# A change to a kernel

A Trainium2 kernel in raw Bass. Each change is traced through the code before it is run; then its result is given, and at the end why.

## The inputs

The reference program's inputs, by name, type and shape:

~~~text
x: float32 [4, 512, 256]
ctx_1024: float32 [4, 1024, 256]
mask_1x1xSxS2_ik0: int32 [1, 1, 512, 1024]
L0_attn_w_qkv: float32 [256, 3072]
L0_attn_w_o: float32 [1024, 256]
L0_attn_log_p: float32 [16, 1, 1]
L0_attn_log_a: float32 [16, 1, 1]
L0_attn_w1: float32 [32, 32]
L0_attn_b1: float32 [32]
L0_attn_w2: float32 [32, 16]
L0_attn_b2: float32 [16]
L0_xattn_Wq: float32 [256, 256]
L0_xattn_Wk: float32 [256, 256]
L0_xattn_Wv: float32 [256, 256]
L0_xattn_Wo: float32 [256, 256]
L0_xattn_bo: float32 [256]
L0_ffn_Wq: float32 [256, 512]
L0_ffn_Wk: float32 [256, 512]
L0_ffn_Ws: float32 [256, 40]
L0_ffn_Wd: float32 [256, 40]
L0_ffn_Wv: float32 [5, 256, 64]
L0_ffn_Wo: float32 [5, 64, 256]
L1_attn_W_qkv: float32 [768, 256]
L1_attn_W_o: float32 [256, 256]
L1_xattn_w_q: float32 [256, 256]
L1_xattn_b_q: float32 [256]
L1_xattn_w_k: float32 [256, 256]
L1_xattn_b_k: float32 [256]
L1_xattn_w_v: float32 [256, 256]
L1_xattn_b_v: float32 [256]
L1_xattn_w_o: float32 [256, 256]
L1_xattn_b_o: float32 [256]
L1_ffn_gate_w: float32 [32, 256]
L1_ffn_gate_bias: float32 [32]
L1_ffn_w_gate: float32 [32, 128, 256]
L1_ffn_w_up: float32 [32, 128, 256]
L1_ffn_w_down: float32 [32, 256, 128]
L1_ffn_sh_gate: float32 [256, 256]
L1_ffn_sh_up: float32 [256, 256]
L1_ffn_sh_down: float32 [256, 256]
~~~

## The kernel

This version passes the check below. Parts that the changes do not touch are left out, as marked.

~~~python
import itertools
import numpy as np
import concourse.bass as bass
from concourse import mybir
from contextlib import ExitStack
F32 = mybir.dt.float32
BF16 = mybir.dt.bfloat16
I32 = mybir.dt.int32
ALU = mybir.AluOpType
ACT = mybir.ActivationFunctionType
AX = mybir.AxisListType
P = 128
B, S, DM = 4, 512, 256
NI = S // P
KD = DM // P
CTX = 1024
BANK = 512
NEG = -1e30
MASKED = -float(2 ** 30)
STAGES = "ABCDEF"
def rope_half_tables():
    d = 64
    inv = (1.0 / 10000.0 ** (np.arange(0, d, 2, dtype=np.float32) / np.float32(d))).astype(np.float32)
    ang = np.outer(np.arange(S, dtype=np.float32), inv).astype(np.float32).T
    cos, sin = np.cos(ang.astype(np.float64)), np.sin(ang.astype(np.float64))
    return np.tile(cos, (4, 1)).astype(np.float32), np.tile(sin, (4, 1)).astype(np.float32)
def rope_pair_tables():
    d = 16
    inv = (np.float32(10000.0) ** (np.arange(0, d, 2, dtype=np.float32) / np.float32(d))).astype(np.float32)
    ang = (np.arange(S, dtype=np.float32)[:, None] / inv[None, :]).astype(np.float32)
    ang = np.repeat(ang, 2, axis=1).T
    cos, sin = np.cos(ang.astype(np.float64)), np.sin(ang.astype(np.float64))
    sin[0::2] = -sin[0::2]
    return np.repeat(cos, 8, axis=0).astype(np.float32), np.repeat(sin, 8, axis=0).astype(np.float32)
class Chain:
    def __init__(self, eng, sem):
        self.eng, self.sem, self.n = eng, sem, 0
    def link(self, ins):
        self.n += 1
        ins.then_inc(self.sem, 1)
        self.eng.wait_ge(self.sem, self.n)
def clear_all(eng, sems):
    nums = sorted({s.num for s in sems})
    firsts = [n for n in nums if n - 1 not in nums]
    lasts = [n for n in nums if n + 1 not in nums]
    for a, b in zip(firsts, lasts):
        eng.sem_clear(range(a, b + 1))
class Steps:
    def __init__(self, eng, bars, clears):
        self.eng, self.bars, self.clears, self.k = eng, bars, clears, 0
    def end(self):
        k = self.k % 3
        self.k += 1
        self.eng.drain().then_inc(self.bars[k], 1)
        self.eng.wait_ge(self.bars[k], 5)
        if self.clears:
            self.eng.sem_clear(self.bars[(k - 1) % 3])
    def end_round(self, sems=()):
        self.end()
        if self.clears:
            clear_all(self.eng, sems)
        self.end()
        while self.k % 3:
            self.end()
class Attn16:
    def __init__(self, name, nk, causal, masked, rope, cross):
        self.name, self.nk, self.causal, self.masked, self.rope, self.cross = name, nk, causal, masked, rope, cross
        self.nj = nk // P
        self.halves = nk // BANK
# ... lines 70 to 81 stand in the diff
        if causal:
            self.s_tiles = [(i, 0, (i + 1) * P) for i in range(NI)]
            self.units = [[j] for j in range(self.nj)]
        else:
            self.s_tiles = [(i, f * BANK, BANK) for i in range(NI) for f in range(self.halves)]
            self.units = [[2 * u, 2 * u + 1] for u in range(self.nj // 2)]
        self.half = self.nj // 2
        self.steps = 4 * self.nj + self.half
        self.ns = len(self.s_tiles)
        self.slots, self.slots_to = self.slot_order()
        self.tile_slot = {x[1:]: k for k, x in enumerate(self.slots) if x[0] == "s"}
        self.den_slot = {x[1]: k for k, x in enumerate(self.slots) if x[0] == "den"}
        self.norm_slot = {x[1]: k for k, x in enumerate(self.slots) if x[0] == "norm"}
    def bank(self, e):
        return 2 + e % 4 if self.cross else self.step * e % 6
    def pairs_at(self, t):
        out = []
        if t < 4 * self.nj:
            out.append((2 * (t // self.nj), t % self.nj))
        if t >= self.half:
            out.append((2 * ((t - self.half) // self.nj) + 1, (t - self.half) % self.nj))
        return out
    def first_step(self, m):
        return m * self.half
    def turn(self, t):
        return sum(len(self.pairs_at(x)) for x in range(t))
    def slot_order(self):
        ns, lead = self.ns, 4
        rate = 2 * ns // self.half
        tiles = [("s", h, e) for h in range(NH) for e in range(ns)]
        order, ends, at = list(tiles[:2 * ns + lead]), [], 2 * ns + lead
        ends.append(len(order))
        for t in range(self.steps + 3):
            g, r = divmod(t - self.half - self.nj - 1, self.nj)
            if 0 <= g < 4 and r == 0:
                order.append(("den", g))
            order += tiles[at:at + rate]
            at += rate
            g, r = divmod(t - self.half - self.nj - 2, self.nj)
            if 0 <= g < 4 and r == 0:
                order.append(("norm", g))
            ends.append(len(order))
        return order, ends
    def rows_after(self, t):
        def ready(t):
            return sum(self.tile_slot[h, self.ns - 1] < self.slots_to[t] for h in range(NH)) if t >= 0 else 0
        return range(ready(t - 1) if t > 0 else 0, ready(t))
NH = 16
HD = 16
NE, NSH = 32, 2
WARM_LN, WARM_T, WARM_STACK = 22, 6, 22
NRING = 6
CB = Attn16("B", CTX, False, False, False, True)
CD = Attn16("D", S, True, False, True, False)
CE = Attn16("E", CTX, False, True, False, True)
# ... lines 137 to 144 stand in the diff
def decoder(nc, io, out, rounds=B):
    ctx = ExitStack()
    with ctx:
        def sb(name, shape, dt=F32):
            return ctx.enter_context(nc.sbuf_tensor(name, shape, dt))
        def sem(name):
            s = ctx.enter_context(nc.semaphore(name))
            counting.append(s)
            return s
        counting = []
        x = sb("x", [P, NI, DM])
        xn = sb("xn", [P, NI, DM])
        xnT = sb("xnT", [P, KD, S])
        ctxT = sb("ctxT", [P, KD, CTX])
        ident = sb("ident", [P, P])
        identb = sb("identb", [P, P], BF16)
        caus = sb("caus", [P, P], BF16)
        causT = sb("causT", [P, P], BF16)
        selden = sb("selden", [P, P])
        mneg = sb("mneg", [P, NI, CTX], BF16)
        mnegT = sb("mnegT", [P, CTX // P, S], BF16)
        live = sb("live", [P, S])
        livec = sb("livec", [P, NI])
        half = sb("half", [P, NI])
        st6 = sb("st6", [P, NI, 6])
        mv = sb("mv", [P, NI, 2])
        rstd = sb("rstd", [P, NI])
        rt = sb("rt", [P, NI])
        cosD = sb("cosD", [P, S])
        sinD = sb("sinD", [P, S])
        boB = sb("boB", [P, DM])
        bvE = sb("bvE", [P, DM])
        boE = sb("boE", [P, DM])
        ones = sb("ones_row", [1, P])
        bqE = sb("bqE", [P, 2])
        bkE = sb("bkE", [P, 2])
        tri = sb("tri", [P, 8, 8])
        selE = sb("selE", [96, NE, P], BF16)
        gateW = sb("gateW", [P, KD, NE])
        gateB = sb("gateB", [P, NE])
        rank5 = sb("rank5", [P, 5])
        NWIN = 632
        biasA = sb("biasA", [P, NWIN])
        kerA = sb("kerA", [P, NWIN])
        w1A = sb("w1A", [P, 2, 64])
        w2A = sb("w2A", [P, 32])
        b1A = sb("b1A", [P, 1])
        cosA = sb("cosA", [P, S])
        sinA = sb("sinA", [P, S])
        WCOLS = 3712
        wbuf = sb("wbuf", [P, 2, WCOLS])
        ps = ctx.enter_context(nc.psum_tensor("ps", [P, 8, BANK], F32))
        bars = [ctx.enter_context(nc.semaphore(f"phase{k}")) for k in range(3)]
        setup_loaded = ctx.enter_context(nc.semaphore("setup_loaded"))
        setup_dve = ctx.enter_context(nc.semaphore("setup_dve"))
        setup_pool_sem = ctx.enter_context(nc.semaphore("setup_pool"))
        setup_pe_sem = ctx.enter_context(nc.semaphore("setup_pe"))
        setup_act = ctx.enter_context(nc.semaphore("setup_act"))
        ctx_loaded = sem("ctx_loaded")
        x_stored = ctx.enter_context(nc.semaphore("x_stored"))
        dve_chain = sem("dve_chain")
        pool_chain = sem("pool_chain")
        ln_var = sem("ln_var")
        ln_pow = sem("ln_pow")
        ln_xn = sem("ln_xn")
        ln_tr = sem("ln_tr")
        ln_T = sem("ln_T")
        next_var = sem("next_var")
        next_pow = sem("next_pow")
        next_xn = sem("next_xn")
        next_tr = sem("next_tr")
        next_T = sem("next_T")
        w_loaded = {s: sem(f"w_loaded_{s}") for s in "BCDE"}
# ... lines 218 to 224 stand in the diff
            with ExitStack() as inner:
                return fn(lambda name, shape, dt=F32: inner.enter_context(nc.sbuf_tensor(name, shape, dt)))
        NVAL = 4
        def attn16_mem(sb2):
            m = {}
            m["QS"] = sb2("QS", [P, NH, S], BF16)
            m["KS"] = sb2("KS", [P, NH, CTX], BF16)
            m["VP"] = sb2("VP", [P, CTX // P, NH, 32])
            m["mx"] = sb2("mx", [P, 2, NI, 2])
            m["nm"] = sb2("nm", [P, NI])
            m["nr"] = sb2("nr", [P, NI])
            m["nmp"] = sb2("nmp", [P, 2, NI, 3], BF16)
            m["rq"] = sb2("rq", [P, NI, 4])
            m["rqs"] = sb2("rqs", [P, NI, 4, 32])
            m.update(scope(lambda sb3: dict(QP=sb3("QP", [P, 3, 2, S], BF16), KP=sb3("KP", [P, 3, 2, CTX], BF16),
                                            val=sb3("val", [P, NVAL, BANK]), rope=sb3("rope", [P, BANK]), rest=sb3("rest", [P, BANK]))))
            m["OT"] = sb2("OT", [P, 4, S])
            m["ON"] = sb2("ON", [P, 4, S])
            sb2("parts_end", [P, 512])
# ... lines 244 to 251 stand in the diff
        def W(stage, first, cols):
            return wbuf[:, slot_of[stage], first:first + cols]
        def ln_stats(ch, rows, var):
            for i in range(NI):
                last = nc.vector.bn_stats(out=st6[:, i, :], in_=rows[:, i, :])
            ch.link(last)
            for i in range(NI):
                last = nc.vector.bn_aggr(out=mv[:, i, :], in_=st6[:, i, :])
            ch.link(last)
            nc.vector.tensor_scalar(mv[:, :, 1], mv[:, :, 1], 1e-5, None, ALU.add).then_inc(var, 1)
        def ln_scaled(dve, ch, rows, powered, n, done):
            dve.wait_ge(powered, n + 1)
            ch.link(nc.vector.tensor_tensor(rt[:, :], rstd[:, :], rstd[:, :], ALU.mult))
            ch.link(nc.vector.tensor_tensor(rt[:, :], rt[:, :], mv[:, :, 1], ALU.mult))
            ch.link(nc.vector.tensor_scalar(rt[:, :], rt[:, :], -0.5, 1.5, ALU.mult, ALU.add))
            ch.link(nc.vector.tensor_tensor(rstd[:, :], rstd[:, :], rt[:, :], ALU.mult))
            for i in range(NI):
                nc.vector.tensor_scalar(xn[:, i, :], rows[:, i, :], mv[:, i, 0:1], rstd[:, i:i + 1],
                                        ALU.subtract, ALU.mult).then_inc(done, 1)
        def ln_dve(dve, ch, n):
            ln_stats(ch, x, ln_var)
            ln_scaled(dve, ch, x, ln_pow, n, ln_xn)
        def ln_pool(pool, n):
            pool.wait_ge(ln_var, n + 1)
            nc.gpsimd.tensor_tensor(rstd[:, :], mv[:, :, 1], half[:, :], ALU.pow).then_inc(ln_pow, 1)
        xnTA = wbuf[:, 0, 2560:2560 + KD * S].rearrange("p (k c) -> p k c", k=KD)
        def next_pool(pool):
            pool.wait_ge(next_var, 1)
            nc.gpsimd.tensor_tensor(rstd[:, :], mv[:, :, 1], half[:, :], ALU.pow).then_inc(next_pow, 1)
        def next_pe(pe, k, bank):
            pe.wait_ge(next_xn, NI)
            for i in range(NI):
                last = nc.tensor.transpose(ps[:, bank, i * P:(i + 1) * P], xn[:, i, k * P:(k + 1) * P], ident[:, :])
            last.then_inc(next_tr, 1)
        def next_act(act, k, bank):
            act.wait_ge(next_tr, k + 1)
            nc.scalar.activation(xnTA[:, k, :], ps[:, bank, :], ACT.Copy).then_inc(next_T, 1)
        def keep_warm(count, bank=7):
            for _ in range(count):
                nc.tensor.matmul(ps[:, bank, :], identb[:, :], mneg[:, 0, 0:BANK], start=True, stop=True)
        def ln_pe(pe, n):
            for i in range(NI):
                pe.wait_ge(ln_xn, NI * n + i + 1)
                for k in range(KD):
                    last = nc.tensor.transpose(ps[:, k, i * P:(i + 1) * P], xn[:, i, k * P:(k + 1) * P], ident[:, :])
            last.then_inc(ln_tr, 1)
        def ln_act(act, n):
            act.wait_ge(ln_tr, n + 1)
            for k in range(KD):
                last = nc.scalar.activation(xnT[:, k, :], ps[:, k, :], ACT.Copy)
            last.then_inc(ln_T, 1)
# ... lines 303 to 332 stand in the diff
            nc.gpsimd.memset(vp[:, :, HD:HD + 1], 1.0).then_inc(sm[c.name, "v_zero"], 1)
        def a16_pe(pe, c, n):
            m = M16
            g = lambda s: sm[c.name, s]
            src = ctxT if c.cross else xnT
            nw = 4 if c.rope else 2
            wq, wk = 0, (2 if c.rope else 1) * KD * DM
            wv = nw * KD * DM
            wo = wv + KD * DM
            pe.wait_ge(w_loaded[c.name], 16)
            if c.cross:
                pe.wait_ge(ctx_loaded, 16)
            def project(e):
                kind, t, f = c.tiles[e]
                if e >= c.banks_deep:
                    pe.wait_ge(g("val"), e - c.banks_deep + 1)
                for v in range(c.step):
                    base = (wq if kind == "q" else wk) + v * KD * DM
                    for k in range(KD):
                        rhs = xnT[:, k, :] if kind == "q" else src[:, k, f * BANK:(f + 1) * BANK]
                        last = nc.tensor.matmul(ps[:, c.bank(e) + v, :], W(c.name, base + k * DM + t * P, P), rhs,
                                                start=(k == 0), stop=(k == KD - 1))
                last.then_inc(g("proj"), 1)
            def values(j):
                if j >= 2:
                    pe.wait_ge(g("v_up"), j - 1)
                for e in range(2):
                    jt = 2 * j + e
                    o = ps[:, 6 + j % 2, e * DM:(e + 1) * DM]
                    for k in range(KD):
                        last = nc.tensor.matmul(o, src[:, k, jt * P:(jt + 1) * P],
                                                W(c.name, wv + k * DM, DM), start=(k == 0), stop=(k == KD - 1 and not c.masked))
                    if c.masked:
                        last = nc.tensor.matmul(o, ones[:, :], bvE[0:1, :], start=False, stop=True)
                last.then_inc(g("v_mm"), 1)
            if c.cross:
                for e in range(4):
                    project(e)
                ln_pe(pe, n)
                values(0)
                pe.wait_ge(ln_T, n + 1)
                for e in (4, 5):
                    project(e)
            else:
                keep_warm(WARM_LN)
                ln_pe(pe, n)
                keep_warm(WARM_T)
                pe.wait_ge(ln_T, n + 1)
                for e in range(4):
                    project(e)
                values(0)
            for j in range(1, c.nj // 2):
                values(j)
            pe.wait_ge(g("v_up"), c.nj // 2)
            pe.wait_ge(g("val"), len(c.tiles))
            keep_warm(WARM_STACK)
            plain = not (c.causal or c.masked)
# ... lines 390 to 396 stand in the diff
                                        start=True, stop=not c.causal)
                if c.causal:
                    last = nc.tensor.matmul(ps[:, k % 2, i * P:(i + 1) * P], identb[:, :], caus[:, :], start=False, stop=True)
                last.then_inc(g("slot_mm"), 1)
            def den_turned(k):
                gq = c.slots[k][1]
                pe.wait_ge(g("o_up"), 2 * gq + 2)
                for i in range(NI):
                    last = nc.tensor.matmul(ps[:, k % 2, 4 * i:4 * i + 4], m["OT"][:, gq, i * P:(i + 1) * P], selden[:, :].rearrange("p (a b) -> p a b", a=4)[:, :, 0],
                                            start=True, stop=True)
                last.then_inc(g("slot_mm"), 1)
            def inverse_spread(k):
                gq = c.slots[k][1]
                pe.wait_ge(g("recip"), gq + 1)
                for i in range(NI):
                    last = nc.tensor.matmul(ps[:, k % 2, i * P:(i + 1) * P], m["rqs"][:, i, :, :].rearrange("p e d -> p (e d)"), ident[:, :],
                                            start=True, stop=True)
                last.then_inc(g("slot_mm"), 1)
            def fill(first, end):
                for k in range(first, end):
                    if k >= 2:
                        pe.wait_ge(g("slot_free"), k - 1)
                    if c.slots[k][0] == "s":
                        scores(k)
                    elif c.slots[k][0] == "den":
                        den_turned(k)
                    else:
                        inverse_spread(k)
            def max_row(h):
                pe.wait_ge(g("m_parts"), h + 1)
                if h:
                    pe.wait_ge(g("m_row"), h)
                for i in range(NI):
                    last = nc.tensor.matmul(ps[KR:KST, 7, i * P:(i + 1) * P], m["nmp"][:, h % 2, i, :], identb[:, :],
                                            start=True, stop=True)
                last.then_inc(g("m_mm"), 1)
            def scores_t(t, x):
                k = c.turn(t) + x
                mp, j = c.pairs_at(t)[x]
                if k == 0:
                    pe.wait_ge(g("k_ones"), 16)
                if j == 0:
                    pe.wait_ge(g("m_row"), 2 * mp + 2)
                if k >= 2:
                    pe.wait_ge(g("exp"), k - 1)
                q0 = j * P if c.causal else 0
                for e in range(2):
                    o = ps[:, 2 + 2 * (k % 2) + e, 0:S - q0]
                    h = 2 * mp + e
                    last = nc.tensor.matmul(o, m["KS"][0:KST, h, j * P:(j + 1) * P], m["QS"][0:KST, h, q0:S],
                                            start=True, stop=plain)
                    if c.causal:
                        last = nc.tensor.matmul(o[:, 0:P], identb[:, :], causT[:, :], start=False, stop=True)
                    if c.masked:
                        last = nc.tensor.matmul(o, identb[:, :], mnegT[:, j, :], start=False, stop=True)
                last.then_inc(g("st_mm"), 1)
            def weighted(t):
                pe.wait_ge(g("exp"), c.turn(t + 1))
                for mp, j in c.pairs_at(t):
                    if j == 0 and mp >= 2:
                        pe.wait_ge(g("o_up"), mp - 1)
                    q0 = j * P if c.causal else 0
                    for e in range(2):
                        h = 2 * mp + e
                        r = 32 * (h % 4)
                        last = nc.tensor.matmul(ps[r:r + 32, 6, q0:S], m["VP"][:, j, h, :], m["PT"][:, mp % 2, j % 2, e, 0:S - q0],
                                                start=(j == 0), stop=(j == c.nj - 1), tile_position=(0, r))
                last.then_inc(g("pv"), 1)
            fill(0, c.slots_to[0])
            for h in c.rows_after(0):
                max_row(h)
            for t in range(c.steps):
                scores_t(t, 0)
                mid = (c.slots_to[t] + c.slots_to[t + 1]) // 2
                fill(c.slots_to[t], mid)
                if t:
                    for h in c.rows_after(t):
                        max_row(h)
                if len(c.pairs_at(t)) == 2:
                    scores_t(t, 1)
                fill(mid, c.slots_to[t + 1])
                if t:
                    weighted(t - 1)
            weighted(c.steps - 1)
            fill(c.slots_to[c.steps], c.slots_to[-1])
            for i in range(NI):
                pe.wait_ge(g("slot_free"), c.norm_slot[2] + 1)
                for q in range(3):
                    nc.tensor.matmul(ps[:, Y_BANKS[i], 0:DM], m["ON"][:, q, i * P:(i + 1) * P],
                                     W(c.name, wo + q * DM, DM), start=(q == 0), stop=False)
            for i in range(NI):
                pe.wait_ge(g("slot_free"), c.norm_slot[3] + 1)
                nc.tensor.matmul(ps[:, Y_BANKS[i], 0:DM], m["ON"][:, 3, i * P:(i + 1) * P],
                                 W(c.name, wo + 3 * DM, DM), start=False, stop=True).then_inc(g("y_mm"), 1)
        def a16_act(act, c, n):
            m = M16
            g = lambda s: sm[c.name, s]
            def val(e):
                kind, t, f = c.tiles[e]
                act.wait_ge(g("proj"), e + 1)
                if e >= NVAL:
                    act.wait_ge(g("split"), e - NVAL + 1)
                o = m["val"][:, e % NVAL, :]
                if c.masked:
                    nc.scalar.activation(o, ps[:, c.bank(e), :], ACT.Identity, bias=(bqE if kind == "q" else bkE)[:, t:t + 1]).then_inc(g("val"), 1)
                else:
                    nc.scalar.activation(o, ps[:, c.bank(e), :], ACT.Copy).then_inc(g("val"), 1)
            def values(j):
                act.wait_ge(g("v_mm"), j + 1)
                nc.scalar.activation(m["VP"][:, 2 * j:2 * j + 2, :, 0:HD],
                                     ps[:, 6 + j % 2, :].rearrange("p (j h d) -> p j h d", j=2, d=HD), ACT.Copy).then_inc(g("v_up"), 1)
            if c.cross:
                for e in range(4):
                    val(e)
            ln_act(act, n)
            act.wait_ge(g("v_zero"), 1)
            values(0)
            if c.cross:
                for e in (4, 5):
                    val(e)
            for j in range(1, c.nj // 2):
                values(j)
            def row(h):
                act.wait_ge(g("m_mm"), h + 1)
                nc.scalar.activation(m["QS"][KR:KST, h, :], ps[KR:KST, 7, :], ACT.Copy).then_inc(g("m_row"), 1)
            def exponent(t, x):
                k = c.turn(t) + x
                mp, j = c.pairs_at(t)[x]
                act.wait_ge(g("st_mm"), k + 1)
                if t >= 2:
                    act.wait_ge(g("pv"), t - 1)
                w = S - j * P if c.causal else S
                b0 = 2 + 2 * (k % 2)
                nc.scalar.activation(m["PT"][:, mp % 2, j % 2, :, 0:w], ps[:, b0:b0 + 2, 0:w], ACT.Exp,
                                     scale=HD ** -0.5).then_inc(g("exp"), 1)
            def gather(t):
                for mp, j in c.pairs_at(t):
# ... lines 534 to 540 stand in the diff
                row(h)
            for t in range(c.steps):
                exponent(t, 0)
                if t:
                    for h in c.rows_after(t):
                        row(h)
                if len(c.pairs_at(t)) == 2:
                    exponent(t, 1)
                if t:
                    gather(t - 1)
            gather(c.steps - 1)
        def a16_dve(dve, ch, c):
            m = M16
            g = lambda s: sm[c.name, s]
            def parts(dst, src, rest, last_sem):
                ch.link(nc.vector.tensor_copy(dst(0), src))
                ch.link(nc.vector.tensor_tensor(rest, src, dst(0), ALU.subtract))
                ch.link(nc.vector.tensor_copy(dst(1), rest))
                nc.vector.tensor_tensor(dst(2), rest, dst(1), ALU.subtract).then_inc(last_sem, 1)
            for k, e in enumerate(c.split_order):
                kind, t, f = c.tiles[e]
                if c.rope:
                    dve.wait_ge(g("proj"), e + 1)
                    b0 = c.bank(e)
                    if e >= 1:
                        dve.wait_ge(g("split"), e)
                    ch.link(nc.vector.tensor_tensor(m["rope"][:, :], ps[:, b0 + 1, :], sinD[:, :], ALU.mult))
                    ch.link(nc.vector.tensor_tensor(m["val"][:, e % NVAL, :], ps[:, b0, :], cosD[:, :], ALU.mult))
                    nc.vector.tensor_tensor(m["val"][:, e % NVAL, :], m["val"][:, e % NVAL, :], m["rope"][:, :], ALU.add).then_inc(g("val"), 1)
                dve.wait_ge(g("val"), e + 1)
                if c.masked and kind == "q":
                    ch.link(nc.vector.tensor_tensor(m["val"][:, e % NVAL, :], m["val"][:, e % NVAL, :], live[:, :], ALU.mult))
                if k >= 1:
                    dve.wait_ge(g("split"), k)
                dst = (lambda a: m["QP"][:, a, t, :]) if kind == "q" else (lambda a: m["KP"][:, a, t, f * BANK:(f + 1) * BANK])
                parts(dst, m["val"][:, e % NVAL, :], m["rest"][:, :], g("split"))
            def maximum(k):
                _, h, e = c.slots[k]
                i, f, w = c.s_tiles[e]
                if c.masked:
                    nc.vector.tensor_tensor_reduce(ps[:, k % 2, 0:w], ps[:, k % 2, 0:w], mneg[:, i, f:f + w], 1.0, NEG, ALU.add, ALU.max,
                                                   m["mx"][:, h % 2, i, f // BANK:f // BANK + 1]).then_inc(g("slot_free"), 1)
                    return
                nc.vector.tensor_reduce(m["mx"][:, h % 2, i, f // BANK:f // BANK + 1], ps[:, k % 2, 0:w], AX.X, ALU.max,
                                        negate=True).then_inc(g("slot_free"), 1)
            def negated(h):
                dve.wait_ge(g("slot_free"), c.tile_slot[h, c.ns - 1] + 1)
                if c.halves == 2:
                    ch.link(nc.vector.tensor_tensor(m["nm"][:, :], m["mx"][:, h % 2, :, 0], m["mx"][:, h % 2, :, 1], ALU.max if c.masked else ALU.min))
                nm = m["nm"][:, :] if c.halves == 2 else m["mx"][:, h % 2, :, 0]
                if h >= 2:
                    dve.wait_ge(g("m_mm"), h - 1)
                parts(lambda a: m["nmp"][:, h % 2, :, a], nm, m["nr"][:, :], g("m_parts"))
                dve.wait_ge(g("m_parts"), h + 1)
            for k, slot in enumerate(c.slots):
                dve.wait_ge(g("slot_mm"), k + 1)
                if slot[0] == "s":
                    maximum(k)
                    if slot[2] == c.ns - 1:
                        negated(slot[1])
                elif slot[0] == "den":
                    nc.vector.reciprocal(m["rq"][:, :, :], ps[:, k % 2, 0:4 * NI].rearrange("p (i e) -> p i e", i=NI)).then_inc(g("slot_free"), 1)
                    dve.wait_ge(g("slot_free"), k + 1)
                    if slot[1]:
                        dve.wait_ge(g("slot_mm"), c.norm_slot[slot[1] - 1] + 1)
                    nc.vector.tensor_copy(m["rqs"][:, :, :, :], spread(m["rq"][:, :, :], 3, [P, NI, 4, 32])).then_inc(g("recip"), 1)
                else:
                    gq = slot[1]
                    nc.vector.tensor_tensor(m["ON"][:, gq, :], m["OT"][:, gq, :], ps[:, k % 2, :], ALU.mult).then_inc(g("slot_free"), 1)
            for i in range(NI):
                dve.wait_ge(g("y_mm"), i + 1)
                ch.link(nc.vector.tensor_tensor(x[:, i, :], x[:, i, :], ps[:, Y_BANKS[i], 0:DM], ALU.add))
                bo = {"B": boB, "E": boE}.get(c.name)
                if bo is not None:
                    ch.link(nc.vector.tensor_tensor(x[:, i, :], x[:, i, :], bo[:, :], ALU.add))
        EXTRA = {}
        SETUP_MORE = {}
        def named(prefix, *names):
            if prefix in STAGES:
                for n in names:
                    sm[prefix, n] = sem(f"{n}_{prefix}")
        def spread(ap, axis, shape):
            return ap.unsqueeze(axis).broadcast_to(shape)
        def top_mask(ch, v, groups, n, keep, c1, c2, mask):
            shape = [P, groups, n, n]
            other, own = spread(v, 2, shape), spread(v, 3, shape)
            earlier = spread(tri[:, 0:n, 0:n], 1, shape)
# ... lines 628 to 633 left out
        def first_largest(ch, v, groups, one, best):
            shape = [P, groups, 5]
            ch.link(nc.vector.tensor_reduce(best, v, AX.X, ALU.max))
            ch.link(nc.vector.tensor_tensor(one, v, spread(best, 2, shape), ALU.is_equal))
            ch.link(nc.vector.tensor_tensor(one, one, spread(rank5[:, :], 1, shape), ALU.mult))
            ch.link(nc.vector.tensor_reduce(best, one, AX.X, ALU.max))
            ch.link(nc.vector.tensor_tensor(one, one, spread(best, 2, shape), ALU.is_equal))
# ... lines 641 to 645 left out
        CH, CW, CN = 8, 64, 5
        named("C", "gated", "gl_mm", "sig", "gl_free", "xv_mm", "xv_up", "qk_mm", "qk_up", "s_mm", "negm", "exp", "tr", "pt_up", "v_up", "pv",
              "o_up", "ob_mm", "attn", "ae_pool", "ae_dve", "aet_mm", "aet_up", "y_mm")
        def c_mem(sb2):
            m = {}
            m["qk"] = sb2("c_qk", [P, 8, S])
# ... lines 652 to 662 left out
            m["Pr"] = sb2("c_P", [P, 2, 2, S])
            m["PT"] = sb2("c_PT", [P, 2, 2, NI, S])
# ... lines 665 to 667 left out
            m["OT"] = sb2("c_OT", [P, 2, S])
# ... lines 669 to 671 left out
            m["aeT"] = sb2("c_aeT", [P, 3, S])
# ... lines 673 to 683 left out
        def c_pe(pe, _, n, st):
# ... lines 685 to 728 left out
            def weighted(q):
                pe.wait_ge(g("pt_up"), 2 * NI * (q + 1))
                if q <= 1:
                    pe.wait_ge(g("v_up"), NI * (q + 1))
# ... lines 733 to 763 left out
            def expert_turn(i):
# ... lines 765 to 767 left out
                for t, rows in enumerate(KT_AE):
                    last = nc.tensor.transpose(ps[0:rows, i % 2, t * P:(t + 1) * P], m["ae2"][:, i, t * P:t * P + rows], ident[:, :])
                last.then_inc(g("aet_mm"), 1)
            def expert_out(i):
                pe.wait_ge(g("aet_up"), i + 1)
                for t, rows in enumerate(KT_AE):
# ... lines 774 to 785 left out
        def c_act(act, _, n, st):
# ... lines 787 to 793 left out
            for x, e in enumerate(C_TILES):
# ... lines 795 to 816 left out
            for i in range(NI):
                act.wait_ge(g("aet_mm"), i + 1)
                for t, rows in enumerate(KT_AE):
                    last = nc.scalar.activation(m["aeT"][0:rows, t, i * P:(i + 1) * P], ps[0:rows, i % 2, t * P:(t + 1) * P], ACT.Copy)
                last.then_inc(g("aet_up"), 1)
        def mix(ch, part, i, done):
# ... lines 823 to 828 left out
            val = spread(m["xv"][:, i, :].rearrange("p (e k) -> p e k", e=CN), 2, shape)
            gate = spread(m["sg"][:, i, h0 * CN:(h0 + nh) * CN].rearrange("p (h e) -> p e h", e=CN), 3, shape)
            ch.link(nc.vector.tensor_tensor(prod, val, gate, ALU.mult))
            ch.link(nc.vector.tensor_tensor(half, by[:, 0:2, :], by[:, 2:4, :], ALU.add))
            ch.link(nc.vector.tensor_tensor(half[:, 0, :], half[:, 0, :], half[:, 1, :], ALU.add))
            nc.vector.tensor_tensor(m["V"][:, i, h0 * CW:(h0 + nh) * CW], half[:, 0, :], by[:, 4, :], ALU.add).then_inc(sm["C", "v_up"], 1)
            ch.eng.wait_ge(sm["C", "v_up"], done)
        def c_pool(pool, ch, n, st):
# ... lines 837 to 840 left out
            for q in range(POOL_PAIRS):
                pool.wait_ge(g("attn"), q + 1)
                for e in range(CN):
                    pick = spread(m["msk"][:, 1, :, :].rearrange("p (i a) e -> p i a e", i=NI)[:, :, 2 * q:2 * q + 2, e], 3, [P, NI, 2, CW])
# ... lines 845 to 851 left out
        def c_dve(dve, ch, n, st):
# ... lines 853 to 882 left out
            def scaled(q, i):
                return nc.vector.tensor_tensor(m["at"][:, q % 2, i, :].rearrange("p (h k) -> p h k", h=2),
                                               ps[:, 6 + q % 2, i * P:(i + 1) * P].rearrange("p (h k) -> p h k", h=2),
                                               spread(m["rden"][:, i, 2 * q:2 * q + 2], 2, [P, 2, CW]), ALU.mult)
            def picked(q, i):
                shape = [P, CN, 2, CW]
                out = spread(m["at"][:, q % 2, i, :].rearrange("p (h k) -> p h k", h=2), 1, shape)
                pick = spread(m["msk"][:, 1, i * CH + 2 * q:i * CH + 2 * q + 2, :].rearrange("p h e -> p e h"), 3, shape)
# ... lines 891 to 942 left out
        def f_mem(sb2):
# ... lines 944 to 958 left out
            m["cT"] = sb2("f_cT", [96, S], BF16)
            m["si"] = sb2("f_si", [P, 2, S])
            m["gu"] = sb2("f_gu", [P, 2, S])
            m["tm"] = sb2("f_tm", [P, S])
# ... lines 963 to 1046 left out
        def f_dve(dve, ch, n, st):
            m = MF
            g = lambda s: sm["F", s]
            def gate():
# ... lines 1051 to 1054 left out
                ch.link(nc.vector.tensor_tensor(f2("sb"), f2("sc"), spread(gateB[:, :], 1, [P, NI, NE]), ALU.add))
# ... lines 1056 to 1063 left out
                ch.link(nc.vector.tensor_tensor(m["mb"][:, :, :].rearrange("p i (g e) -> p (i g) e", e=4), by4,
                                                spread(m["gm"][:, :, :].rearrange("p i g -> p (i g)"), 2, [P, NI * 8, 4]), ALU.mult))
# ... lines 1066 to 1076 left out
                ch.link(nc.vector.tensor_tensor(f2("mb"), f2("mb"), spread(m["sum"][:, :], 2, [P, NI, NE]), ALU.mult))
# ... lines 1078 to 1114 left out
        sk = [nc.dram_tensor(f"scores{i}", (AU * AH, AQ * (i + 1) * P), F32, kind="Internal").ap() for i in range(NI)]
        named("A", "rope", "qk_mm", "qk_up", "s_mm", "s_up", "v_mm", "v_up", "out0", "out1", "out2", "out3", "fin0", "fin1", "fin2", "fin3",
# ... lines 1117 to 1120 left out
        def a1_mem(sb2):
            return dict(V=sb2("a_V", [P, NI, AH * AW]), X=sb2("a_X", [P, 16 * S]), Y=sb2("a_Y", [P, NI * AQ * P]),
# ... lines 1123 to 1139 left out
        A_UNITS = [(n, q) for n, (i, _) in enumerate(CHUNKS) for q in range(0, CH_R[i], 2 * SA_R[i])]
# ... lines 1141 to 1146 left out
        def turn_banks():
# ... lines 1148 to 1158 left out
            order = [u for us in after for u in us]
            return order, [sum(len(us) for us in after[:n]) for n in range(NU + 5)]
        DOWN_FIRST = [FIRST[c + 1] - 1 for c in range(NCHUNK - 1) if FIRST[c + 1] == LAST[c + 1]]
        A_BANKS, BANKS_TO = turn_banks()
        BANK_OF = {u: k for k, u in enumerate(A_BANKS)}
# ... lines 1164 to 1199 left out
        def a_pe(pe, _, n, st):
# ... lines 1201 to 1203 left out
            def project(e):
# ... lines 1205 to 1207 left out
                kind, hf = divmod(r, 2)
                col = kind * HW + (2 * grp + hf) * P
# ... lines 1210 to 1213 left out
            def values(e):
                if e < 4:
                    pe.wait_ge(g("rope"), 7 + e // 2)
                else:
                    pe.wait_ge(g("v_up"), e - 3)
# ... lines 1219 to 1222 left out
                last.then_inc(g("v_mm"), 1)
# ... lines 1224 to 1304 left out
            pe.wait_ge(g("v_up"), 8)
            for k in range(NU + 4):
# ... lines 1307 to 1314 left out
                for y in range(BANKS_TO[k], BANKS_TO[k + 1]):
# ... lines 1316 to 1320 left out
                    elif what == "values":
# ... lines 1322 to 1324 left out
        def a_act(act, _, n, st):
            g = lambda s: sm["A", s]
            m = M2
            for hq in range(NI):
                for k in range(NI):
# ... lines 1330 to 1336 left out
                    if hq >= 2:
                        e = NI * (hq - 2) + k
                        act.wait_ge(g("v_mm"), e + 1)
                        nc.scalar.activation(m["V"][:, e // 2, (e % 2) * BANK:(e % 2 + 1) * BANK], ps[:, 4 + e % 4, :], ACT.Copy).then_inc(g("v_up"), 1)
# ... lines 1341 to 1358 left out
        def a_dve(dve, ch, n, st):
# ... lines 1360 to 1405 left out
            for k in range(NU + 4):
# ... lines 1407 to 1412 left out
                for y in range(BANKS_TO[k], BANKS_TO[k + 1]):
# ... lines 1414 to 1420 left out
                    elif what == "values":
# ... lines 1422 to 1479 left out
        SETUP_MORE.update(sp=more_sp, pool=more_pool, dve=more_dve, act=more_act)
        def setup_mem(sb2):
            return dict(mi=sb2("mi", [P, NI, CTX], I32), mt=sb2("mt", [P, CTX // P, S], I32), dg=sb2("dg", [P, S]),
# ... lines 1483 to 1492 left out
        def setup_pool(pool):
# ... lines 1494 to 1500 left out
            nc.gpsimd.affine_select(out=sv, in_=sv, compare_op=ALU.not_equal, fill=1.0,
                                    base=-HD, pattern=[[-32, 4], [0, 32]], channel_multiplier=1).then_inc(setup_pool_sem, 1)
# ... lines 1503 to 1507 left out
        def setup_vector(dve):
# ... lines 1509 to 1528 left out
            for j in range(CTX // P):
# ... lines 1530 to 1543 left out
        def _(sp):
# ... lines 1545 to 1551 left out
            with sp.Fori(0, rounds) as b:
# ... lines 1553 to 1555 left out
                for n, s in enumerate(STAGES):
# ... lines 1557 to 1571 left out
        def _(pool):
# ... lines 1573 to 1578 left out
            with pool.Fori(0, rounds) as b:
                ch = Chain(pool, pool_chain)
                for n, s in enumerate(STAGES):
# ... lines 1582 to 1590 left out
        def _(act):
# ... lines 1592 to 1598 left out
            with act.Fori(0, rounds) as b:
                for n, s in enumerate(STAGES):
# ... lines 1601 to 1609 left out
        def _(dve):
# ... lines 1611 to 1618 left out
            with dve.Fori(0, rounds) as b:
                ch = Chain(dve, dve_chain)
                for n, s in enumerate(STAGES):
# ... lines 1622 to 1630 left out
        def _(pe):
# ... lines 1632 to 1638 left out
            with pe.Fori(0, rounds) as b:
                for n, s in enumerate(STAGES):
# ... lines 1641 to 1650 left out
def lay_out_more(d, a, ktiles):
# ... lines 1652 to 1666 left out
    perm = np.arange(DM).reshape(2, 8, HD).transpose(0, 2, 1).reshape(-1)
# ... lines 1668 to 1689 left out
def lay_out(i):
# ... lines 1691 to 1694 left out
    def padded_out(w):
        q = np.zeros((NH, 32, w.shape[1]), w.dtype)
        q[:, :HD, :] = w.reshape(NH, HD, -1)
# ... lines 1698 to 1717 left out
def kernel(**inputs):
# ... lines 1719 to 1723 left out
    for name, a in lay_out(inputs).items():
        arrays[f"in_{name}"] = a
        io[name] = nc.dram_tensor(f"in_{name}", a.shape, _mybir.dt.from_np(a.dtype), kind="ExternalInput").ap()
    out = nc.dram_tensor("out_0", (B, S, DM), _mybir.dt.float32, kind="ExternalOutput").ap()
# ... lines 1728 to 1730 left out
~~~

## The check

Each version is built for the chip and then run in the instruction-level simulator with its race detector on. The run must end, and the outputs must be finite and agree with the reference within bounds. A version can fail by a data race, a semaphore race, a deadlock, NaN or inf, wrong values, a read of memory that it has not written, or a refusal by the build. The simulator fills memory that was never written with NaN and refuses most reads of bytes that still belong to an earlier tile. The race detector takes semaphore waits and drains, with what follows from them, as order. Queue order serves between TensorE's matmuls and transposes, except in the row-tile case below; on another engine it does not order a compute instruction's write after an earlier compute instruction's read, whatever the distance. It also counts as data races, when nothing orders them, two engines on one PSUM bank and 32-partition quadrant, reads included; two matmuls from different row tiles of one tiling mode into one bank and quadrant; and two Pool instructions in which different Q7 cores both read or both write the same 16 partitions, the cores being counted from each operand's start partition. A wait on an engine's compute instruction covers its earlier compute instructions. Most reads of SBUF or PSUM bytes last written under another tensor's name are refused, padding included.

## Change 1, to the kernel above

~~~diff
--- before.py
+++ after.py
@@ -70,12 +70,11 @@
         if cross:
             self.tiles = [("k", t, f) for t in range(2) for f in range(self.halves)] + [("q", 0, 0), ("q", 1, 0)]
             self.split_order = [0, 1, 4, 2, 3, 5]
-            self.moves = [("out", "k", 0), ("in", "k", 0), ("out", "q", 0), ("in", "q", 0), ("out", "k", 1), ("in", "k", 1),
-                          ("out", "q", 1), ("in", "q", 1)]
+            self.moves = [(kind, t) for t in range(2) for kind in "kq"]
         else:
             self.tiles = [(kind, t, 0) for t in range(2) for kind in "kq"]
             self.split_order = [0, 1, 2, 3]
-            self.moves = [(way, kind, t) for t in range(2) for way in ("out", "in") for kind in "kq"]
+            self.moves = [(kind, t) for t in range(2) for kind in "kq"]
         self.step = 2 if rope else 1
         self.s_banks = [0, 1]
         self.banks_deep = 4 if cross else 6 // self.step
@@ -137,8 +136,7 @@
 CFG = {"B": CB, "D": CD, "E": CE}
 QPART = [0, 0, 0, 1, 1, 2]
 KPART = [0, 1, 2, 0, 1, 0]
-Q_OUTS = [(0, 0, 3), (1, 3, 2), (2, 5, 1)]
-K_INS = [(0, 3), (3, 2), (5, 1)]
+STACKED = 16 * (len(QPART) + len(KPART))
 KR = 6 * HD
 KST = KR + 3
 Y_BANKS = [2, 3, 4, 5]
@@ -218,7 +216,7 @@
         sm = {}
         for c in CFG:
             if c in STAGES:
-                for n in ("proj", "val", "split", "v_mm", "v_up", "v_zero", "k_ones", "part_out", "stack_in0", "stack_in1", "slot_mm", "slot_free",
+                for n in ("proj", "val", "split", "v_mm", "v_up", "v_zero", "k_ones", "stack_in0", "stack_in1", "slot_mm", "slot_free",
                           "m_parts", "m_mm", "m_row", "st_mm", "exp", "pv", "o_up", "recip", "y_mm"):
                     sm[c, n] = sm["B", n] if c == "D" and "B" in STAGES else sem(f"{n}_{c}")
         def scope(fn):
@@ -244,8 +242,6 @@
             m["PT"] = sb2("PT", [P, 2, 2, 2, BANK])
             return m
         M16 = scope(attn16_mem)
-        qd = nc.dram_tensor("qparts", (2, 6, P, S), BF16, kind="Internal").ap()
-        kd = {n: nc.dram_tensor(f"kparts{n}", (2, 3, P, n), BF16, kind="Internal").ap() for n in (S, CTX)}
         WIDTH = {"B": 2560, "D": 3584, "E": 2560, "C": 3616}
         ORDER = [s for s in "BCDE" if s in STAGES]
         slot_of = {s: n % 2 for n, s in enumerate(ORDER)}
@@ -303,30 +299,15 @@
         def a16_sp(sp, c):
             m = M16
             g = lambda n: sm[c.name, n]
-            outs = 0
             sp.dma_start(m["KS"][KR:KST, :, :].rearrange("p h n -> p (h n)").bitcast(mybir.dt.uint16), io["k_unit"].partition_broadcast(3)).then_inc(g("k_ones"), 16)
-            for way, kind, t in c.moves:
+            for kind, t in c.moves:
                 n = S if kind == "q" else c.nk
-                if way == "out":
-                    last = max(k for k, e in enumerate(c.split_order) if c.tiles[e][:2] == (kind, t))
-                    sp.wait_ge(g("split"), last + 1)
-                if way == "out" and kind == "k":
-                    outs += 1
-                    sp.dma_start(kd[n][t].rearrange("a p n -> p a n"), m["KP"][:, :, t, 0:n]).then_inc(g("part_out"), 16)
-                elif way == "out":
-                    for a, r, times in Q_OUTS:
-                        outs += 1
-                        sp.dma_start(qd[t, r:r + times].rearrange("r p n -> p r n"),
-                                     spread(m["QP"][:, a, t, :], 1, [P, times, n])).then_inc(g("part_out"), 16)
-                elif kind == "k":
-                    sp.wait_ge(g("part_out"), 16 * outs)
-                    for r, times in K_INS:
-                        sp.dma_start(m["KS"][HD * r:HD * (r + times), 8 * t:8 * t + 8, 0:n],
-                                     kd[n][t, 0:times].rearrange("a (d e) n -> (a d) e n", e=8)).then_inc(g(f"stack_in{t}"), 16)
-                else:
-                    sp.wait_ge(g("part_out"), 16 * outs)
-                    sp.dma_start(m["QS"][0:KR, 8 * t:8 * t + 8, :],
-                                 qd[t].rearrange("r (d e) n -> (r d) e n", e=8)).then_inc(g(f"stack_in{t}"), 16)
+                stack, parts, order = (m["QS"], m["QP"], QPART) if kind == "q" else (m["KS"], m["KP"], KPART)
+                last = max(k for k, e in enumerate(c.split_order) if c.tiles[e][:2] == (kind, t))
+                sp.wait_ge(g("split"), last + 1)
+                for r, a in enumerate(order):
+                    sp.dma_start(stack[HD * r:HD * (r + 1), 8 * t:8 * t + 8, 0:n],
+                                 parts[:, a, t, 0:n].rearrange("(d e) n -> d e n", e=8)).then_inc(g(f"stack_in{t}"), 16)
         def a16_pool(pool, ch, c):
             vp = M16["VP"][:, 0:c.nj, :, :].rearrange("p j h d -> p (j h) d")
             ch.link(nc.gpsimd.memset(vp[:, :, HD:32], 0.0))
@@ -390,7 +371,7 @@
             def scores(k):
                 _, h, e = c.slots[k]
                 if h % 8 == 0 and e == 0:
-                    pe.wait_ge(g(f"stack_in{h // 8}"), (len(K_INS) + 1) * 16)
+                    pe.wait_ge(g(f"stack_in{h // 8}"), STACKED)
                 i, f, w = c.s_tiles[e]
                 o = ps[:, k % 2, 0:w]
                 last = nc.tensor.matmul(o, m["QS"][0:KR, h, i * P:(i + 1) * P], m["KS"][0:KR, h, f:f + w],
@@ -534,7 +515,8 @@
                     if j == c.nj - 1:
                         act.wait_ge(g("pv"), t + 1)
                         if mp == 0:
-                            act.wait_ge(g("part_out"), 16 * 2 * (len(Q_OUTS) + 1))
+                            act.wait_ge(g("stack_in0"), STACKED)
+                            act.wait_ge(g("stack_in1"), STACKED)
                         r = 64 * (mp % 2)
                         nc.scalar.activation(m["OT"][r:r + 64, mp // 2, :], ps[r:r + 64, 6, :], ACT.Copy).then_inc(g("o_up"), 1)
             for h in c.rows_after(0):
~~~

### Trace

1. The diff, in its order.
 - `self.moves`, both branches: entries become `(kind, t)`, four per stage, in the order k0, q0, k1, q1.
 - Constants: `Q_OUTS` and `K_INS` go; `STACKED = 16 * (len(QPART) + len(KPART))` comes.
 - Semaphore list: `part_out` goes.
 - DRAM scratch `qd` and `kd` go.
 - `a16_sp`: the two hops through DRAM become one SBUF-to-SBUF DMA per stack part, from `QP`/`KP` into `QS`/`KS`.
 - `scores`: the `stack_in` threshold becomes `STACKED`.
 - `gather`: the `part_out` wait becomes two `stack_in` waits.

2. Does each move start late enough? For a cross stage the tiles are e0=(k,0,0), e1=(k,0,1), e2=(k,1,0), e3=(k,1,1), e4=(q,0,0), e5=(q,1,0), and `split_order` is [0,1,4,2,3,5]. So `last + 1` is 2 for k0, 3 for q0, 5 for k1 and 6 for q1. For stage D the order k0,q0,k1,q1 gives 1,2,3,4. The `split` increment sits on the third part's write, and the two earlier parts were linked through `ch`. The thresholds rise, and nothing that raises `split` waits for one of these moves, so SP cannot block itself. `sp.wait_ge(g("split"), last + 1)` closes this.

3. Does the semaphore count come out? Each t issues six Q and six K DMAs, each `then_inc(..., 16)`: 12 × 16 = 192. `STACKED` is 16 × (6 + 6) = 192. Twelve DMAs share the semaphore, but both readers wait only for the full total, so the Trainium skill's DMA page, which warns that intermediate values do not say which bytes have landed, is satisfied. The old threshold was (3 + 1) × 16 = 64, which matched three K DMAs and one Q DMA.

4. Are the parts paired as before? The old Q_OUTS put part 0 at rows 0–2, part 1 at rows 3–4 and part 2 at row 5, which is `QPART` = [0,0,0,1,1,2]. K_INS read parts 0–2 at 0, 0–1 at 3 and 0 at 5, which is `KPART` = [0,1,2,0,1,0]. Destination partitions are 16r to 16r+15 and heads 8t to 8t+7. The intended source row is 8d+e, as in the old `(d e)` view. The intention matches.

5. Which waits went with `part_out`? One ordered the second hop after the first; that second hop is gone. The other guarded `OT`, which lies over `QP` and `KP`. Sizes per partition: QP is 3·2·512·2 = 6144 B and KP is 3·2·1024·2 = 12288 B, in all 18432 B. OT (8192) + ON (8192) + `parts_end` (2048) is also 18432 B. The first `OT` write now follows 192 on both semaphores, hence all 24 DMAs that read those parts. `ON` is written after `OT` through `o_up`, `den` and `norm`. The overlay is ordered for the bytes that the DMAs are meant to read.

6. Is the new source operand legal? It is `parts[:, a, t, 0:n].rearrange("(d e) n -> d e n", e=8)`. The partition axis of an SBUF tensor of 128 rows is split: dim 0 has 16 steps of eight partitions, dim 1 has 8 steps of one whole partition, and dim 2 has n elements. Formerly the same `(d e)` split was applied to `qd` and `kd`, which are DRAM, where a row is just a linear step; the SBUF side of every old hop kept partitions in its leading dim only. The Trainium skill's DMA page says of an SBUF-side pattern whose non-leading dim steps whole partitions that it builds and runs but mis-addresses: the partition comes from dim 0 alone, and later steps are applied inside that partition's row. The exemption it names is for a destination walked through a DGE shape register; this is a source with a plain pattern.

7. Follow that for the first move of stage B, k0, r=0, a=0. KP's row is 12288 B, and measured from the start of QP, KP starts at 6144.
 - e=0 reads partition 8d at 6144, correct data for row 8d.
 - e=1 reads the same partition 8d at 18432, past KP's end. The scoped tensors after KP are `val` (8192 B), `rope` (2048) and `rest` (2048), filling 18432 to 30720. So 1024 bf16 elements, 2048 B, come from `val` slot 0, which holds fp32 values under another name.
 - e=2 starts at 30720, just past `rest`. `PT` starts after `parts_end` at 18432 and is 2·2·2·512·4 = 16384 B long, ending at 34816, so these are bytes of `PT`. In round 1 stage B no `exponent` has yet written `PT`.
 - e=7 starts at 6144 + 7·12288 = 92160, beyond the whole M16 overlay.
 
 Only e=0 of eight heads is right.

8. The Q moves behave likewise. QP's row is 6144 B, so e=1 of q0 lands on KP at 6144, e=2 at 12288 is KP again, and e=3 at 18432 is `val`. Every part of every head other than 8t is affected, in stages B, D and E alike.

9. Could a wait make these reads harmless? None is relevant: the bytes are wrong, not early. In addition, the e=1 read of `val` slot 0 is unordered against `val(4)` on ScalarE, which waits only for `proj` and `split`. That is a possible race, but the address fault comes with the very first transfer.

10. Could the build stop it first? That page says the compiler rejects only the plain transposed form, and this is not plainly that. No printed line asserts on the pattern. Dim 0 as a step of eight partitions is not itself described as refused for a DMA. A simulator that resolved the pattern flatly would yield row 8d+e and correct values; that remains the main way to pass.

11. Weighing. Counts, thresholds, part order and the overlay guard all hold. The decisive access is the partition-split SBUF source. By the stated address rule the first K move reads past KP into `val`, then into unwritten `PT` bytes, before any score is formed. The forecast is a read of another tensor's or never-written memory, ahead of wrong values or the possible race on `val`; a refusal by the build is the next likeliest failure.

Verdict before the run: it reads memory that it has not written, or goes out of bounds (chance of passing: 30 in 100).

### Result

The version was refused by the build.

~~~text
AssertionError: Cannot rearrange SBTensorHandle or PSumTensorHandle across different partitions
  line 1710, in kernel: decoder(nc, io, out, B)
  line 1525, in decoder: @block.sync
  line 1540, in _: a16_sp(sp, CFG[s])
  line 310, in a16_sp: parts[:, a, t, 0:n].rearrange("(d e) n -> d e n", e=8)).then_inc(g(f"stack_in{t}"), 16)
~~~

## Trying a fix

Step 6 names the fault: line 310, reached from `a16_sp(sp, CFG[s])`, splits the partition axis of `QP` or `KP` by `rearrange("(d e) n -> d e n", e=8)`. A repair must keep partitions in dim 0, for instance with one direct DMA per head and `STACKED` counting all eight heads.

~~~diff
--- before.py
+++ after.py
@@ -137,5 +137,5 @@
 QPART = [0, 0, 0, 1, 1, 2]
 KPART = [0, 1, 2, 0, 1, 0]
-STACKED = 16 * (len(QPART) + len(KPART))
+STACKED = 16 * 8 * (len(QPART) + len(KPART))
 KR = 6 * HD
 KST = KR + 3
@@ -307,6 +307,7 @@
                 sp.wait_ge(g("split"), last + 1)
                 for r, a in enumerate(order):
-                    sp.dma_start(stack[HD * r:HD * (r + 1), 8 * t:8 * t + 8, 0:n],
-                                 parts[:, a, t, 0:n].rearrange("(d e) n -> d e n", e=8)).then_inc(g(f"stack_in{t}"), 16)
+                    for e in range(8):
+                        sp.dma_start(stack[HD * r:HD * (r + 1), 8 * t + e, 0:n],
+                                     parts[e:P:8, a, t, 0:n]).then_inc(g(f"stack_in{t}"), 16)
         def a16_pool(pool, ch, c):
             vp = M16["VP"][:, 0:c.nj, :, :].rearrange("p j h d -> p (j h) d")
~~~

For each `e`, `parts[e:P:8, ...]` names the 16 rows 8d+e, and both sides have shape 16 by n with partitions in dim 0. Each `stack_in` gets 12 × 8 × 16 = 1536, the new `STACKED`, so the reads of the stacks and the first `OT` write still follow every move. The main risk is a refusal of the partition step of eight; a limit on DMAs in flight is a smaller one. A pass is more likely than not. Chance of passing: 72 in 100.

The patched version passed the check.

The run confirms that the strided partition slice builds and that 1536 is the right full count; the patched version was not run on a chip. The patch cures the fault: partitions stay in dim 0 on both sides, and rows 8d+e still reach head 8t+e. The direct copy is kept, but each part's single DMA becomes eight, so a stage issues 192 of them in place of 24. No wait was added.

## Why change 1 failed

The deciding rule comes from the builder: a `rearrange` of an SBUF or PSUM handle may not reach across different partitions, as the `(d e)` split of the partition axis does, and it is refused while the kernel is traced. Before the change the `(d e)` split acted only on `kd[n][t, 0:times]` and `qd[t]`, which are DRAM tensors, while the SBUF side of each hop kept its partitions whole. The Trainium skill's DMA page describes an SBUF-side pattern that steps partitions in a later dim as one that builds and runs; here this library's `rearrange` refuses first.

On a chip. The build refuses this version, so no program exists and nothing reaches a chip.

The trace in hindsight. Step 6 found the right expression and the right property, the split partition axis. Step 10 then took the page's sentence on what the compiler rejects too far: `rearrange` runs earlier, while Python traces `a16_sp`, and can assert on its own. Nothing printed showed that assertion. The printed code did show that SBUF and PSUM rearranges keep `p` whole, as in `"p h n -> p (h n)"` and `"p (j h d) -> p j h d"`, and that the `(d e)` splits stood only on `qd` and `kd`. Step 6 noted this contrast without weighing it toward a refusal, and step 11 ranked a refusal only second, so the forecast of a read of unwritten or out-of-bounds memory was wrong.

The offsets in steps 7 and 8 (18432, 30720, 92160) recount correctly but describe a program that was never built. The possible race on `val` in step 9 rests on the same misaddressing; the patched version reads only rows of `QP` and `KP`, so it lacks it. Step 3's 192 was right for one DMA per part, and the patched version needs 1536, eight times as much. The 18432 B of step 5 hold.

To carry over. When a DMA hop through DRAM is replaced by a direct SBUF-to-SBUF copy, check each rearrange that moves onto the SBUF operand: in raw Bass, one of an `SBTensorHandle` that reaches across partitions, as a split of the partition axis does, is refused by this builder while the kernel is traced.
